# Context part of the first tower layer moved to stacked high/low FP32R operands, with staging in reused buffers and extra matmuls in the tail

A Trainium2 kernel in raw Bass, reviewed for correctness before it was run.

## The reference

~~~python
import numpy as np
import jax
import jax.numpy as jnp
def _softmax(x, axis=-1):
    return jax.nn.softmax(x, axis=axis)
def _gelu(x):
    return jax.nn.gelu(x, approximate=True)
def _silu(x):
    return jax.nn.silu(x)
def _sigmoid(x):
    return jax.nn.sigmoid(x)
def _layernorm(x, axis=-1, eps=1e-05):
    m = jnp.mean(x, axis=axis, keepdims=True)
    v = jnp.var(x, axis=axis, keepdims=True)
    return (x - m) / jnp.sqrt(v + eps)
def _scatter_add(tgt, idx, src, axis=0):
    return tgt.at[idx].add(src)
def _segment_sum(src, seg, n):
    return jax.ops.segment_sum(src, seg, n)
kernel_name = 'mk_dlrm_tower_d1_rec_r8_6bf48a'
def setup_inputs(seed: int=0):
    np.random.seed(seed)
    _w = jnp.asarray
    def _rec_inputs():
        import jax
        import jax.numpy as jnp
        _tk = jax.random.key(seed)
        dense_ctx = jax.random.normal(jax.random.fold_in(_tk, 190), (512, 16), jnp.float32)
        ids = jnp.stack([jax.random.randint(jax.random.fold_in(_tk, 200 + f), (512,), 0, v, jnp.int32) for f, v in enumerate([12500, 1000, 125000, 1000, 125000, 12500, 1000, 125000, 12500, 1000, 12500, 125000, 125000, 125000, 1250, 1000, 125000, 1000, 1250, 12500, 125000, 12500, 125000, 125000, 1000, 1000, 125000, 1000, 1250, 125000, 12500, 125000, 12500, 12500, 12500, 125000, 12500, 12500, 1000])], axis=1)
        tbl_0 = 0.05 * jax.random.normal(jax.random.fold_in(_tk, 500 + 0), (12500, 16), jnp.float32)
        tbl_1 = 0.05 * jax.random.normal(jax.random.fold_in(_tk, 500 + 1), (1000, 16), jnp.float32)
        tbl_2 = 0.05 * jax.random.normal(jax.random.fold_in(_tk, 500 + 2), (125000, 16), jnp.float32)
        tbl_3 = 0.05 * jax.random.normal(jax.random.fold_in(_tk, 500 + 3), (1000, 16), jnp.float32)
        tbl_4 = 0.05 * jax.random.normal(jax.random.fold_in(_tk, 500 + 4), (125000, 16), jnp.float32)
        tbl_5 = 0.05 * jax.random.normal(jax.random.fold_in(_tk, 500 + 5), (12500, 16), jnp.float32)
        tbl_6 = 0.05 * jax.random.normal(jax.random.fold_in(_tk, 500 + 6), (1000, 16), jnp.float32)
        tbl_7 = 0.05 * jax.random.normal(jax.random.fold_in(_tk, 500 + 7), (125000, 16), jnp.float32)
        tbl_8 = 0.05 * jax.random.normal(jax.random.fold_in(_tk, 500 + 8), (12500, 16), jnp.float32)
        tbl_9 = 0.05 * jax.random.normal(jax.random.fold_in(_tk, 500 + 9), (1000, 16), jnp.float32)
        tbl_10 = 0.05 * jax.random.normal(jax.random.fold_in(_tk, 500 + 10), (12500, 16), jnp.float32)
        tbl_11 = 0.05 * jax.random.normal(jax.random.fold_in(_tk, 500 + 11), (125000, 16), jnp.float32)
        tbl_12 = 0.05 * jax.random.normal(jax.random.fold_in(_tk, 500 + 12), (125000, 16), jnp.float32)
        tbl_13 = 0.05 * jax.random.normal(jax.random.fold_in(_tk, 500 + 13), (125000, 16), jnp.float32)
        tbl_14 = 0.05 * jax.random.normal(jax.random.fold_in(_tk, 500 + 14), (1250, 16), jnp.float32)
        tbl_15 = 0.05 * jax.random.normal(jax.random.fold_in(_tk, 500 + 15), (1000, 16), jnp.float32)
        tbl_16 = 0.05 * jax.random.normal(jax.random.fold_in(_tk, 500 + 16), (125000, 16), jnp.float32)
        tbl_17 = 0.05 * jax.random.normal(jax.random.fold_in(_tk, 500 + 17), (1000, 16), jnp.float32)
        tbl_18 = 0.05 * jax.random.normal(jax.random.fold_in(_tk, 500 + 18), (1250, 16), jnp.float32)
        tbl_19 = 0.05 * jax.random.normal(jax.random.fold_in(_tk, 500 + 19), (12500, 16), jnp.float32)
        tbl_20 = 0.05 * jax.random.normal(jax.random.fold_in(_tk, 500 + 20), (125000, 16), jnp.float32)
        tbl_21 = 0.05 * jax.random.normal(jax.random.fold_in(_tk, 500 + 21), (12500, 16), jnp.float32)
        tbl_22 = 0.05 * jax.random.normal(jax.random.fold_in(_tk, 500 + 22), (125000, 16), jnp.float32)
        tbl_23 = 0.05 * jax.random.normal(jax.random.fold_in(_tk, 500 + 23), (125000, 16), jnp.float32)
        tbl_24 = 0.05 * jax.random.normal(jax.random.fold_in(_tk, 500 + 24), (1000, 16), jnp.float32)
        tbl_25 = 0.05 * jax.random.normal(jax.random.fold_in(_tk, 500 + 25), (1000, 16), jnp.float32)
        tbl_26 = 0.05 * jax.random.normal(jax.random.fold_in(_tk, 500 + 26), (125000, 16), jnp.float32)
        tbl_27 = 0.05 * jax.random.normal(jax.random.fold_in(_tk, 500 + 27), (1000, 16), jnp.float32)
        tbl_28 = 0.05 * jax.random.normal(jax.random.fold_in(_tk, 500 + 28), (1250, 16), jnp.float32)
        tbl_29 = 0.05 * jax.random.normal(jax.random.fold_in(_tk, 500 + 29), (125000, 16), jnp.float32)
        tbl_30 = 0.05 * jax.random.normal(jax.random.fold_in(_tk, 500 + 30), (12500, 16), jnp.float32)
        tbl_31 = 0.05 * jax.random.normal(jax.random.fold_in(_tk, 500 + 31), (125000, 16), jnp.float32)
        tbl_32 = 0.05 * jax.random.normal(jax.random.fold_in(_tk, 500 + 32), (12500, 16), jnp.float32)
        tbl_33 = 0.05 * jax.random.normal(jax.random.fold_in(_tk, 500 + 33), (12500, 16), jnp.float32)
        tbl_34 = 0.05 * jax.random.normal(jax.random.fold_in(_tk, 500 + 34), (12500, 16), jnp.float32)
        tbl_35 = 0.05 * jax.random.normal(jax.random.fold_in(_tk, 500 + 35), (125000, 16), jnp.float32)
        tbl_36 = 0.05 * jax.random.normal(jax.random.fold_in(_tk, 500 + 36), (12500, 16), jnp.float32)
        tbl_37 = 0.05 * jax.random.normal(jax.random.fold_in(_tk, 500 + 37), (12500, 16), jnp.float32)
        tbl_38 = 0.05 * jax.random.normal(jax.random.fold_in(_tk, 500 + 38), (1000, 16), jnp.float32)
        _rk = jax.random.fold_in(_tk, 7)
        W_top1 = 0.05 * jax.random.normal(jax.random.fold_in(_tk, 801), (400, 512), jnp.float32)
        W_top2 = 0.0441942 * jax.random.normal(jax.random.fold_in(_tk, 802), (512, 256), jnp.float32)
        W_top3 = 0.0625 * jax.random.normal(jax.random.fold_in(_tk, 803), (256, 1), jnp.float32)
        b_top1 = jnp.zeros((512,), jnp.float32)
        b_top2 = jnp.zeros((256,), jnp.float32)
        return (dense_ctx, ids, tbl_0, tbl_1, tbl_2, tbl_3, tbl_4, tbl_5, tbl_6, tbl_7, tbl_8, tbl_9, tbl_10, tbl_11, tbl_12, tbl_13, tbl_14, tbl_15, tbl_16, tbl_17, tbl_18, tbl_19, tbl_20, tbl_21, tbl_22, tbl_23, tbl_24, tbl_25, tbl_26, tbl_27, tbl_28, tbl_29, tbl_30, tbl_31, tbl_32, tbl_33, tbl_34, tbl_35, tbl_36, tbl_37, tbl_38, W_top1, b_top1, W_top2, b_top2, W_top3)
    dense_ctx, ids, tbl_0, tbl_1, tbl_2, tbl_3, tbl_4, tbl_5, tbl_6, tbl_7, tbl_8, tbl_9, tbl_10, tbl_11, tbl_12, tbl_13, tbl_14, tbl_15, tbl_16, tbl_17, tbl_18, tbl_19, tbl_20, tbl_21, tbl_22, tbl_23, tbl_24, tbl_25, tbl_26, tbl_27, tbl_28, tbl_29, tbl_30, tbl_31, tbl_32, tbl_33, tbl_34, tbl_35, tbl_36, tbl_37, tbl_38, W_top1, b_top1, W_top2, b_top2, W_top3 = _rec_inputs()
    def _L0_rec_setup():
        import jax, jax.numpy as jnp
        import numpy as np
        B, F0, D = (512, 39, 16)
        CIN = [128, 128, 128]
        def _cin_layer(X0, Xi, W, b):
            H = W.shape[0]
            F0_, Fi = (X0.shape[1], Xi.shape[1])
            Wr = W.reshape(H, F0_, Fi)
            return jnp.einsum('hjk,bjd,bkd->bhd', Wr, X0, Xi) + b[None, :, None]
        key = jax.random.key(seed)
        ks = jax.random.split(key, 4)
        x = jax.random.normal(ks[0], (B, F0, D), dtype=jnp.float32)
        fields = [F0] + CIN
        inp = {'embedded_features': x}
        for i in range(len(CIN)):
            cin = F0 * fields[i]
            cout = fields[i + 1]
            kw = jax.random.fold_in(ks[1], i)
            inp[f'W{i}'] = jax.random.normal(kw, (cout, cin), dtype=jnp.float32) / np.sqrt(cin)
            inp[f'b{i}'] = jnp.zeros((cout,), dtype=jnp.float32)
        return inp
    _L0_rec_all = _L0_rec_setup()
    _L0_rec_in = {k: v for k, v in _L0_rec_all.items() if k in ('W0', 'b0', 'W1', 'b1', 'W2', 'b2')}
    del _L0_rec_all
    return {'dense_ctx': dense_ctx, 'ids': ids, 'tbl_0': tbl_0, 'tbl_1': tbl_1, 'tbl_2': tbl_2, 'tbl_3': tbl_3, 'tbl_4': tbl_4, 'tbl_5': tbl_5, 'tbl_6': tbl_6, 'tbl_7': tbl_7, 'tbl_8': tbl_8, 'tbl_9': tbl_9, 'tbl_10': tbl_10, 'tbl_11': tbl_11, 'tbl_12': tbl_12, 'tbl_13': tbl_13, 'tbl_14': tbl_14, 'tbl_15': tbl_15, 'tbl_16': tbl_16, 'tbl_17': tbl_17, 'tbl_18': tbl_18, 'tbl_19': tbl_19, 'tbl_20': tbl_20, 'tbl_21': tbl_21, 'tbl_22': tbl_22, 'tbl_23': tbl_23, 'tbl_24': tbl_24, 'tbl_25': tbl_25, 'tbl_26': tbl_26, 'tbl_27': tbl_27, 'tbl_28': tbl_28, 'tbl_29': tbl_29, 'tbl_30': tbl_30, 'tbl_31': tbl_31, 'tbl_32': tbl_32, 'tbl_33': tbl_33, 'tbl_34': tbl_34, 'tbl_35': tbl_35, 'tbl_36': tbl_36, 'tbl_37': tbl_37, 'tbl_38': tbl_38, 'W_top1': W_top1, 'b_top1': b_top1, 'W_top2': W_top2, 'b_top2': b_top2, 'W_top3': W_top3, 'L0_rec_W0': _L0_rec_in['W0'], 'L0_rec_b0': _L0_rec_in['b0'], 'L0_rec_W1': _L0_rec_in['W1'], 'L0_rec_b1': _L0_rec_in['b1'], 'L0_rec_W2': _L0_rec_in['W2'], 'L0_rec_b2': _L0_rec_in['b2']}
def reference(dense_ctx, ids, tbl_0, tbl_1, tbl_2, tbl_3, tbl_4, tbl_5, tbl_6, tbl_7, tbl_8, tbl_9, tbl_10, tbl_11, tbl_12, tbl_13, tbl_14, tbl_15, tbl_16, tbl_17, tbl_18, tbl_19, tbl_20, tbl_21, tbl_22, tbl_23, tbl_24, tbl_25, tbl_26, tbl_27, tbl_28, tbl_29, tbl_30, tbl_31, tbl_32, tbl_33, tbl_34, tbl_35, tbl_36, tbl_37, tbl_38, W_top1, b_top1, W_top2, b_top2, W_top3, L0_rec_W0, L0_rec_b0, L0_rec_W1, L0_rec_b1, L0_rec_W2, L0_rec_b2):
    import jax
    import jax.numpy as jnp
    def _L0_rec_ref(embedded_features, W0, b0, W1, b1, W2, b2):
        import jax, jax.numpy as jnp
        import numpy as np
        B, F0, D = (512, 39, 16)
        CIN = [128, 128, 128]
        def _cin_layer(X0, Xi, W, b):
            H = W.shape[0]
            F0_, Fi = (X0.shape[1], Xi.shape[1])
            Wr = W.reshape(H, F0_, Fi)
            return jnp.einsum('hjk,bjd,bkd->bhd', Wr, X0, Xi) + b[None, :, None]
        X0 = embedded_features
        Ws = [(W0, b0), (W1, b1), (W2, b2)]
        Xi = X0
        res = []
        for W, b in Ws:
            Xi = _cin_layer(X0, Xi, W, b)
            res.append(Xi.sum(axis=2))
        return jnp.concatenate(res, axis=1)
    e = jnp.stack([tbl_0[ids[:, 0]], tbl_1[ids[:, 1]], tbl_2[ids[:, 2]], tbl_3[ids[:, 3]], tbl_4[ids[:, 4]], tbl_5[ids[:, 5]], tbl_6[ids[:, 6]], tbl_7[ids[:, 7]], tbl_8[ids[:, 8]], tbl_9[ids[:, 9]], tbl_10[ids[:, 10]], tbl_11[ids[:, 11]], tbl_12[ids[:, 12]], tbl_13[ids[:, 13]], tbl_14[ids[:, 14]], tbl_15[ids[:, 15]], tbl_16[ids[:, 16]], tbl_17[ids[:, 17]], tbl_18[ids[:, 18]], tbl_19[ids[:, 19]], tbl_20[ids[:, 20]], tbl_21[ids[:, 21]], tbl_22[ids[:, 22]], tbl_23[ids[:, 23]], tbl_24[ids[:, 24]], tbl_25[ids[:, 25]], tbl_26[ids[:, 26]], tbl_27[ids[:, 27]], tbl_28[ids[:, 28]], tbl_29[ids[:, 29]], tbl_30[ids[:, 30]], tbl_31[ids[:, 31]], tbl_32[ids[:, 32]], tbl_33[ids[:, 33]], tbl_34[ids[:, 34]], tbl_35[ids[:, 35]], tbl_36[ids[:, 36]], tbl_37[ids[:, 37]], tbl_38[ids[:, 38]]], axis=1)
    z = _L0_rec_ref(e, L0_rec_W0, L0_rec_b0, L0_rec_W1, L0_rec_b1, L0_rec_W2, L0_rec_b2)
    z = z.reshape(z.shape[0], -1)
    h = jnp.concatenate([z, dense_ctx], axis=1)
    h = jnp.maximum(h @ W_top1 + b_top1, 0.0)
    h = jnp.maximum(h @ W_top2 + b_top2, 0.0)
    y = h @ W_top3
    return y
_drawn_inputs = setup_inputs
def setup_inputs(seed=0):
    import zlib
    import numpy as np
    out = dict(_drawn_inputs(seed))
    spreads = {'b_top1': (0.0, 0.1),
     'b_top2': (0.0, 0.1),
     'L0_rec_b0': (0.0, 0.1),
     'L0_rec_b1': (0.0, 0.1),
     'L0_rec_b2': (0.0, 0.1)}
    factors = {'tbl_0': 8.0,
     'tbl_1': 5.868,
     'tbl_2': 5.364,
     'tbl_3': 6.789,
     'tbl_4': 8.0,
     'tbl_5': 8.0,
     'tbl_6': 8.0,
     'tbl_7': 6.86,
     'tbl_8': 8.0,
     'tbl_9': 8.0,
     'tbl_10': 8.0,
     'tbl_11': 6.856,
     'tbl_12': 8.0,
     'tbl_13': 8.0,
     'tbl_14': 4.286,
     'tbl_15': 5.528,
     'tbl_16': 8.0,
     'tbl_17': 8.0,
     'tbl_18': 8.0,
     'tbl_19': 6.095,
     'tbl_20': 7.27,
     'tbl_21': 8.0,
     'tbl_22': 8.0,
     'tbl_23': 8.0,
     'tbl_24': 8.0,
     'tbl_25': 7.318,
     'tbl_26': 6.029,
     'tbl_27': 8.0,
     'tbl_28': 8.0,
     'tbl_29': 8.0,
     'tbl_30': 6.613,
     'tbl_31': 6.39,
     'tbl_32': 8.0,
     'tbl_33': 6.508,
     'tbl_34': 8.0,
     'tbl_35': 7.584,
     'tbl_36': 8.0,
     'tbl_37': 6.34,
     'tbl_38': 8.0,
     'L0_rec_W0': 3.206}
    for name, (base, spread) in spreads.items():
        noise = np.random.default_rng([zlib.crc32(name.encode()), seed]).standard_normal(out[name].shape)
        drawn = base * np.exp(spread * noise) if base else spread * noise
        out[name] = jnp.asarray(drawn.astype(out[name].dtype))
    for name, factor in factors.items():
        out[name] = (out[name] * factor).astype(out[name].dtype)
    return out
~~~

## The kernel before

This version passed the check below.

Parts that the change does not touch are left out, as marked.

~~~python
import concourse.bass as bass
from concourse import mybir
from contextlib import ExitStack
FP32 = mybir.dt.float32
FP32R = mybir.dt.float32r
INT32 = mybir.dt.int32
ALU = mybir.AluOpType
ACT = mybir.ActivationFunctionType
AX = mybir.AxisListType
B, F, D, H, CTX = 512, 39, 16, 128, 16
TOP1, TOP2 = 512, 256
BLOCK_B, MACRO_B, TILE_B = 128, 32, 8
BLOCKS = B // BLOCK_B
MACROS = BLOCK_B // MACRO_B
TILES = MACRO_B // TILE_B
COLS = MACRO_B * D
SHIFTS = (F + 1) // 2
STACK = 3
ROWS = STACK * F
GROUPS = -(-SHIFTS // STACK)
SHIFT = [[k + GROUPS * i for i in range(STACK)] for k in range(GROUPS)]
GROUP_ROWS = [F * sum(s < SHIFTS for s in SHIFT[k]) for k in range(GROUPS)]
XX_ROWS = ROWS + GROUPS - 1
Z_RING = 3
QUADS = 10
GATHERS = -(-MACRO_B // STACK)
GATHER_ROWS = [F * sum(c * GATHERS + g < MACRO_B for c in range(STACK)) for g in range(GATHERS)]
STAGE_COLS = [D * min(GATHERS, MACRO_B - c * GATHERS) for c in range(STACK)]
EMBS = 4
FIRST_PARTS = [range(0, 3), range(3, 6), range(6, 8), range(8, GATHERS)]
FIRST_G = [[(-((c - TILE_B * t) // STACK), -((c - TILE_B * (t + 1)) // STACK)) for c in range(STACK)]
           for t in range(TILES)]
FIRST_SAMPLES = [min(GATHERS, MACRO_B - c * GATHERS) for c in range(STACK)]
REP_COLS = 4 * F
F_X0, F_X0_OUT, F_PICK, F_PICK_OUT, F_XT_OUT, F_LAYER0, F_X1 = 0, 1, 3, 4, 5, 7, 7
F_G = 8
F_S_COLUMNS = 30
F_S_PAIR = [30 + k for k in range(GROUPS)]
F_S_ADD = [32 + k for k in range(GROUPS)]
F_S_X1, F_S_X1L, F_S_Z1 = 38, 39, 31
F_S_W0 = 16
WARM_UPS = 14
GATHER_ORDER = [(M, g) for M in range(2, MACROS * BLOCKS) for g in range(GATHERS)]
GATHER_QUOTA = [6, 5, 3, 4] + [3] * 4 + [3, 3, 3, 2] * (MACROS * BLOCKS - 2)
S_COLUMNS = 2
S_PAIR = [1 + 9 * k // 2 for k in range(GROUPS)]
S_HIGH = [s + 1 for s in S_PAIR]
S_LOW = [s + 3 for s in S_PAIR]
S_ADD = [s + 6 for s in S_PAIR]
SPLIT = (0, 2, 4, 6)
HALVES_RING = 2
S_Z1 = 1
Q_X2 = 7
Q_LAYER2 = 4
S_Z3, S_Z3_STEP, S_Z3_OUT, S_H1, S_H2, S_Y = 15, 5, 23, 26, 31, 35
QUAD_J = [list(range(36, 39))] + [list(range(4 * q, 4 * q + 4)) for q in reversed(range(9))]
SLOTS = TILES * QUADS
RING = 5
GJ = F + 1
C1 = TOP1 // 128
C2 = TOP2 // 128
W1_PARTS = 3
TILES_BLOCK = MACROS * TILES
CHAIN_TILE = 20
A_TILE = 5
SUM_TILE = 3
# ... lines 67 to 70 left out
def build(nc, table, ids, base_d, eye_d, w0_d, w1_d, w2_d, b1_d, cols_d, wt1_d, wt2_d, ctx_d, out):
    with ExitStack() as ctx:
        def sb(name, shape, dt=FP32):
            return ctx.enter_context(nc.sbuf_tensor(name, shape, dt))
        def bank(name):
            return ctx.enter_context(nc.psum_tensor(name, [128, 512], FP32))
        def sem(name):
            return ctx.enter_context(nc.semaphore(name))
        row_of = sb("row_of", [ROWS, MACROS * BLOCKS * GATHERS], INT32)
        base = sb("base", [ROWS, MACROS * BLOCKS * GATHERS], INT32)
        idx_all = sb("idx_all", [ROWS, MACROS * BLOCKS * GATHERS], INT32)
        emb = sb("emb", [ROWS, EMBS, GATHERS * D])
        xx = sb("xx", [XX_ROWS, 2, COLS])
# ... lines 84 to 87 left out
        w0 = sb("w0", [ROWS, GROUPS * H])
        w0h = sb("w0h", [ROWS, GROUPS * H], FP32R)
        w0l = sb("w0l", [ROWS, GROUPS * H], FP32R)
        w1h = sb("w1h", [H, F * H], FP32R)
        w1l = sb("w1l", [H, F * H], FP32R)
        w2 = sb("w2", [H, F, H])
        g_all = sb("g_all", [H, GJ, BLOCK_B])
        w1_raw = g_all[:, 0:F, :].rearrange("k j h -> k (j h)")
        b1 = sb("b1", [128, H])
        cols = sb("cols", [128, C1 + 2 * C2 + 2])
        b2d = sb("b2d", [128, 1])
        wt1 = sb("wt1", [128, 3, TOP1])
        wt1c = sb("wt1c", [128, TOP1])
        wt2 = sb("wt2", [128, C1, TOP2])
        ctxt = sb("ctxt", [128, B])
        fac_a = sb("fac_a", [ROWS, 2, COLS])
        fac_b = sb("fac_b", [ROWS, GROUPS, COLS])
        w0_parts = fac_b[:].rearrange("p k c -> p (k c)")[:, 0:2 * GROUPS * H].rearrange("p (a h) -> p a h", a=2)
        z0 = sb("z0", [ROWS, Z_RING, COLS])
        first_z0 = z0[:].rearrange("p r c -> p (r c)")[:, 0:GROUPS * 128].rearrange("p (k c) -> p k c", c=128)
        z0h = sb("z0h", [ROWS, HALVES_RING, COLS], FP32R)
        z0l = sb("z0l", [ROWS, HALVES_RING, COLS], FP32R)
        x1f = sb("x1f", [H, COLS])
        x1h = sb("x1h", [H, 2, COLS], FP32R)
        x1l = sb("x1l", [H, 2, COLS], FP32R)
        x0t = sb("x0t", [128, 2, TILES, GJ])
        bd = sb("bd", [128, 2, TILES, TILE_B, GJ])
        start = sb("start", [128, 2, 3, H])
        prod = sb("prod", [128, 2, 4, 4 * H])
        parts = sb("parts", [128, 2, 4, H, 2])
        chain = [parts[:, :, i // 2, :, i % 2] for i in range(4)]
        prod_sum = parts[:, :, 2:4].rearrange("p t a h i -> p t a i h")
        x2t = sb("x2t", [128, 2, H])
        z1 = sb("z1", [H, B])
        z2 = sb("z2", [H, BLOCK_B])
        z3 = sb("z3", [H, BLOCK_B])
        h1 = sb("h1", [128, C1, BLOCK_B])
        h2 = sb("h2", [128, C2, BLOCK_B])
        y = sb("y", [1, B])
        bt1 = [cols[:, c:c + 1] for c in range(C1)]
        bt2 = [cols[:, C1 + c:C1 + c + 1] for c in range(C2)]
        wt3 = [cols[:, C1 + C2 + c:C1 + C2 + c + 1] for c in range(C2)]
        b0 = cols[:, C1 + 2 * C2:C1 + 2 * C2 + 1]
        b2 = cols[:, C1 + 2 * C2 + 1:C1 + 2 * C2 + 2]
        p_u = [bank(f"p_u{i}") for i in range(RING)]
        p_x1 = bank("p_x1")
        p_g = bank("p_g")
        p_tower = bank("p_tower")
        idx_in = sem("idx_in")
        eye_set = sem("eye_set")
        eye_made = sem("eye_made")
        w0_in = sem("w0_in")
        w1_in = [sem(f"w1_in{i}") for i in range(W1_PARTS)]
        w2_in = sem("w2_in")
        b1_in = sem("b1_in")
        cols_in = sem("cols_in")
        tower_in = sem("tower_in")
        context_cleared = sem("context_cleared")
        idx_made = sem("idx_made")
        gathered = [sem(f"gathered{i}") for i in range(EMBS)]
        first_in = [sem(f"first_in{t}") for t in range(TILES)]
        rep_set = sem("rep_set")
        rep_made = sem("rep_made")
        rep_a_made = sem("rep_a_made")
        f_x0_full = sem("f_x0_full")
        f_x0_made = sem("f_x0_made")
        f_a_full = sem("f_a_full")
        f_b_full = sem("f_b_full")
        f_a_made = sem("f_a_made")
        f_xt_full = sem("f_xt_full")
        f_xt_made = sem("f_xt_made")
# ... lines 159 to 217 left out
        def _(sp):
            def spread(M, par):
# ... lines 220 to 238 left out
                for k in range(GROUPS):
                    need(sp, z0_made, GROUPS * (M - 2) + k + 1 if M > 1 else 0)
                    sp.dma_start(fac_b[0:GROUP_ROWS[k], k, :], xx[k:k + GROUP_ROWS[k], par, :]).then_inc(b_in[k], 16)
            def place_first_bd(t, done):
                for b in range(TILE_B):
                    sp.dma_start(bd[b * D:(b + 1) * D, 0, t:t + 2, b, :], x0t[b * D:(b + 1) * D, 0, t:t + 2, :]
                                 ).then_inc(done, 16)
            def place_bd(par):
                for b in range(TILE_B):
                    sp.dma_start(bd[b * D:(b + 1) * D, par, :, b, :], x0t[b * D:(b + 1) * D, par, :, :]
                                 ).then_inc(bd_in[par], 16)
            def load_tower():
                sp.dma_start(w2[:].rearrange("k j h -> k (j h)"), w2_d).then_inc(w2_in, 16)
                sp.dma_start(wt1[:], wt1_d[0:3 * 128, :].rearrange("(c p) n -> p c n", p=128)).then_inc(tower_in, 16)
                sp.wait_ge(context_cleared, 2)
                sp.dma_start(wt1c[0:CTX, :], wt1_d[3 * 128:3 * 128 + CTX, :]).then_inc(tower_in, 16)
                sp.dma_start(wt2[:], wt2_d.rearrange("(c p) n -> p c n", p=128)).then_inc(tower_in, 16)
                for c in range(STACK):
                    n, at = FIRST_SAMPLES[c], GATHERS * c
                    sp.dma_start(ctxt[0:CTX, c:MACRO_B:STACK], ctx_d[:, at:at + n], allow_slow_non_contiguous=True).then_inc(tower_in, 16)
                sp.dma_start(ctxt[0:CTX, MACRO_B:B], ctx_d[:, MACRO_B:B]).then_inc(tower_in, 16)
            def body(n, has_prev, has_next):
                for m in range(MACROS):
                    M = n * MACROS + m
                    if has_next or m < MACROS - 2:
                        spread(M + 2, m % 2)
                    elif m < MACROS - 1:
                        sp.wait_ge(z0_made, GROUPS * (M + 1))
                    if has_next or m < MACROS - 1:
                        need(sp, g_full, TILES * M)
                        place_bd((m + 1) % 2)
                    if M == 0:
                        load_tower()
# ... lines 272 to 278 left out
            for i in range(W1_PARTS):
                c = slice((W1_PARTS - 1 - i) * step, (W1_PARTS - i) * step)
                sp.dma_start(w1_raw[:, c], w1_d[:, c]).then_inc(w1_in[i], 16)
            sp.wait_ge(bd_cleared, 1)
# ... lines 283 to 292 left out
        def _(pool):
            def gather(M, g, landed):
                rows, e, at = GATHER_ROWS[g], M % EMBS, GATHERS * M + g
                nc.gpsimd.indirect_dma_start(
                    out=emb[0:rows, e, g * D:(g + 1) * D], out_offset=None, in_=table,
                    in_offset=bass.IndirectOffsetOnAxis(ap=idx_all[0:rows, at:at + 1], axis=0)).then_inc(landed, 16)
            def pairs(p, i):
                return prod[:, p, i, :].rearrange("p (a i h) -> p a i h", a=2, i=2)
            def body(n, has_prev, has_next):
                for tt in range(TILES_BLOCK):
                    T = n * TILES_BLOCK + tt
# ... lines 304 to 336 left out
        def _(act):
            def first_columns(t):
                act.wait_ge(f_x0_full, t + 1)
                nc.scalar.activation(first_x0[:, t * 128:(t + 1) * 128], p_x1[0:F, t * 128:(t + 1) * 128],
                                     ACT.Copy).then_inc(f_x0_made, 1)
            def first_factor(t):
                act.wait_ge(f_a_full, t + 1)
                nc.scalar.activation(fac_a[:, 0, t * 128:(t + 1) * 128], p_x1[0:ROWS, t * 128:(t + 1) * 128],
                                     ACT.Copy).then_inc(f_a_made, 1)
            def first_x0t(t):
                act.wait_ge(f_xt_full, t + 1)
                nc.scalar.activation(x0t[:, 0, t, 0:F], p_x1[:, t * 128:t * 128 + F], ACT.Copy).then_inc(f_xt_made, 1)
            def first_x1(t):
                c = slice(t * 128, (t + 1) * 128)
                act.wait_ge(f_l0_full, t + 1)
                nc.scalar.activation(x1f[:, c], p_x1[:, c], ACT.Identity, bias=b0).then_inc(f_x1f_made, 1)
                act.wait_ge(f_x1f_made, t + 1)
                nc.scalar.activation(x1h[:, 0, c], x1f[:, c], ACT.Copy).then_inc(f_x1h_made, 1)
            def evac_x0t(M, pair, par):
                act.wait_ge(xt_full, M)
# ... lines 357 to 361 left out
                nc.scalar.activation(x0t[:, par, :, 0:F],
                                     p_x1[:, 0:TILES * 2 * F].rearrange("p (t j) -> p t j", j=2 * F)[:, :, 0:F],
                                     ACT.Copy).then_inc(x0t_made, 1)
            def high_half(M, i):
                k, r = SPLIT[i], i % HALVES_RING
                rows = GROUP_ROWS[k]
                act.wait_ge(z0_made, GROUPS * (M - 1) + k + 1)
                halves_free(act, M, i)
                nc.scalar.activation(z0h[0:rows, r, :], z0[0:rows, k % Z_RING, :], ACT.Copy).then_inc(z0h_made, 1)
            def evac_x1(M):
                act.wait_ge(l0_added, GROUPS * M)
# ... lines 373 to 380 left out
            def make_x1h(M, par):
                act.wait_ge(x1f_made, M)
                need(act, u_full, SLOTS * (M - 1))
                nc.scalar.activation(x1h[:, par, :], x1f[:], ACT.Copy).then_inc(x1h_made, 1)
            def keep_g(T, tt):
                act.wait_ge(g_full, T + 1)
                nc.scalar.activation(g_all[:, :, TILE_B * tt:TILE_B * (tt + 1)],
                                     p_g[:, 0:TILE_B * GJ].rearrange("h (b j) -> h j b", j=GJ),
                                     ACT.Copy).then_inc(g_kept, 1)
            def scale_quad(T, tt, q):
                p, par, t = tt % 2, (tt // TILES) % 2, tt % TILES
                act.wait_ge(u_full, QUADS * T + q + 1)
                if q == 0:
                    need(act, chained, CHAIN_TILE * (T - 2) + 4)
                    dst = start[:, p].rearrange("p a h -> p (a h)")
                else:
                    need(act, summed, SUM_TILE * (T - 2) + 3)
                    dst = prod[:, p, q // 2 - 1, :]
                u = p_u[(QUADS * tt + q) % RING]
                for i, j in enumerate(QUAD_J[q]):
                    last = nc.scalar.activation(dst[:, i * H:(i + 1) * H], u[:, i * H:(i + 1) * H], ACT.Copy,
                                                scale=x0t[:, par, t, j:j + 1])
                last.then_inc(a_scaled, 1)
            def tower_z(n):
                act.wait_ge(g_kept, TILES_BLOCK * (n + 1))
                nc.scalar.activation(z2[:], g_all[:, F, :], ACT.Copy).then_inc(z3_made, 1)
                act.wait_ge(z3_full, n + 1)
                nc.scalar.activation(z3[:], p_tower[:, 0:BLOCK_B], ACT.Identity, bias=b2d[:]).then_inc(z3_made, 1)
            def tower_h1(n, p_h1):
                act.wait_ge(h1_full, n + 1)
                for c in range(C1):
                    nc.scalar.activation(h1[:, c, :], p_h1[:, c * BLOCK_B:(c + 1) * BLOCK_B], ACT.Relu,
                                         bias=bt1[c]).then_inc(h1_made, 1)
            def tower_h2(n):
                act.wait_ge(h2_full, n + 1)
                for c in range(C2):
                    nc.scalar.activation(h2[:, c, :], p_tower[:, c * BLOCK_B:(c + 1) * BLOCK_B], ACT.Relu,
                                         bias=bt2[c]).then_inc(h2_made, 1)
            def tail_h1():
                for c in range(C1):
                    act.wait_ge(tail_h1_full, c // 2 + 1)
                    nc.scalar.activation(h1[:, c, :], p_u[c // 2][:, c % 2 * BLOCK_B:(c % 2 + 1) * BLOCK_B], ACT.Relu,
                                         bias=bt1[c]).then_inc(tail_h1_made, 1)
            def tail_h2():
                for c in range(C2):
                    act.wait_ge(tail_h2_full, c + 1)
                    nc.scalar.activation(h2[:, c, :], p_u[2 + c][:, 0:BLOCK_B], ACT.Relu,
                                         bias=bt2[c]).then_inc(tail_h2_made, 1)
            def tower_y(n):
                act.wait_ge(y_full, n + 1)
                at = 0
                if n == 0:
                    for c in range(STACK):
                        nc.scalar.activation(y[0:1, at:at + FIRST_SAMPLES[c]], p_tower[0:1, c:MACRO_B:STACK], ACT.Copy)
                        at += FIRST_SAMPLES[c]
                nc.scalar.activation(y[0:1, BLOCK_B * n + at:BLOCK_B * (n + 1)], p_tower[0:1, at:BLOCK_B],
                                     ACT.Copy).then_inc(y_made, 1)
            def body(n, has_prev, has_next):
                for m in range(MACROS):
                    M = n * MACROS + m
# ... lines 441 to 443 left out
                    for s in range(SLOTS):
                        tt = m * TILES + s // QUADS
                        q = s % QUADS
                        T = n * TILES_BLOCK + tt
                        if M == 0 and s == F_S_W0:
                            act.wait_ge(w0_summed, 1)
                            nc.scalar.activation(w0h[:], w0[:], ACT.Copy).then_inc(w0h_made, 1)
                        if M == 0 and tt < TILES - 1:
                            if q == F_X0_OUT:
                                first_columns(tt + 1)
# ... lines 454 to 457 left out
                            if q == F_X1:
                                first_x1(tt + 1)
                        if prepares and s == (F_S_COLUMNS if M == 0 else S_COLUMNS):
                            evac_x0t(M + 1, n * (MACROS // 2) + (m + 1) // 2, (m + 1) % 2)
                        for i in range(len(SPLIT)):
                            if prepares and M > 0 and s == S_HIGH[SPLIT[i]]:
                                high_half(M + 1, i)
                        if prepares and s == (F_S_X1 if M == 0 else S_ADD[-1]):
                            evac_x1(M + 1)
                            make_x1h(M + 1, (m + 1) % 2)
                        if q == (F_G if T == 2 else Q_LAYER2) and T > 1:
                            if tt == 2:
                                need(act, z3_made, 2 * n)
                            keep_g(T - 2, (tt - 2) % TILES_BLOCK)
                        if has_prev and m == 0:
                            if s == S_Z3_OUT:
                                tower_z(n - 1)
                            if s == S_H1:
                                tower_h1(n - 1, p_tower)
                            if s == S_H2:
                                tower_h2(n - 1)
                            if s == S_Y:
                                tower_y(n - 1)
                        if q % 2 == 0:
                            scale_quad(T, tt, q)
            def w1_high(i):
                c = slice((W1_PARTS - 1 - i) * F * H // W1_PARTS, (W1_PARTS - i) * F * H // W1_PARTS)
                act.wait_ge(w1_in[i], 16)
                nc.scalar.activation(w1h[:, c], w1_raw[:, c], ACT.Copy).then_inc(w1h_made, 1)
            act.wait_ge(rep_made, 1)
            for i in range(STACK):
                at = -GROUPS * i % F
                nc.scalar.activation(rep_a[:, i * F:(i + 1) * F], rep[:, at:at + F], ACT.Copy).then_inc(rep_a_made, 1)
            act.wait_ge(cols_in, 16)
            nc.scalar.mul(b2d[:], b2, float(D)).then_inc(b2d_made, 1)
# ... lines 493 to 510 left out
        def _(dve):
            def first_products(t):
                c = slice(t * 128, (t + 1) * 128)
                dve.wait_ge(f_a_made, t + 1)
                need(dve, f_l0_full, t)
                for bank, ks in ((p_g, range(0, 4)), (p_tower, range(4, GROUPS))):
                    n = len(ks)
                    dve.wait_ge(f_b_full, 2 * t + (2 if ks[0] else 1))
                    nc.vector.tensor_tensor(out=first_z0[:, ks[0]:ks[0] + n, :],
                                            in0=bank[0:ROWS, 0:n * 128].rearrange("p (k c) -> p k c", c=128),
                                            in1=fac_a[:, 0:1, c].to_broadcast([ROWS, n, 128]),
                                            op=ALU.mult).then_inc(f_z_made, 1)
            def first_x1l(t):
                c = slice(t * 128, (t + 1) * 128)
                dve.wait_ge(f_x1h_made, t + 1)
                nc.vector.tensor_tensor(out=x1l[:, 0, c], in0=x1f[:, c], in1=x1h[:, 0, c].bitcast(FP32),
                                        op=ALU.subtract).then_inc(f_x1l_made, 1)
            def product(M, pair, par, k):
                rows = GROUP_ROWS[k]
                dve.wait_ge(a_in[par], 16 * STACK * (pair + par))
                dve.wait_ge(b_in[k], 16 * M)
                if M == 1:
                    dve.wait_ge(f_l0_full, TILES)
                need(dve, l0_added, GROUPS * (M - 1) + max(k - Z_RING + 1, 0))
                nc.vector.tensor_tensor(out=z0[0:rows, k % Z_RING, :], in0=fac_b[0:rows, k, :], in1=fac_a[0:rows, par, :],
                                        op=ALU.mult).then_inc(z0_made, 1)
            def low_half(M, i):
                k, r = SPLIT[i], i % HALVES_RING
                rows = GROUP_ROWS[k]
                dve.wait_ge(z0h_made, len(SPLIT) * (M - 2) + i + 1)
                halves_free(dve, M, i)
                nc.vector.tensor_tensor(out=z0l[0:rows, r, :], in0=z0[0:rows, k % Z_RING, :],
                                        in1=z0h[0:rows, r, :].bitcast(FP32), op=ALU.subtract).then_inc(z0l_made, 1)
            def make_x1l(M, par):
                dve.wait_ge(x1h_made, M)
                need(dve, u_full, SLOTS * (M - 1))
                nc.vector.tensor_tensor(out=x1l[:, par, :], in0=x1f[:], in1=x1h[:, par, :].bitcast(FP32),
                                        op=ALU.subtract).then_inc(x1l_made, 1)
            def sum_z1(M):
                if M == 0:
                    dve.wait_ge(f_x1f_made, TILES)
                else:
                    dve.wait_ge(x1f_made, M)
                nc.vector.tensor_reduce(out=z1[:, bass.ds(M * MACRO_B, MACRO_B)],
                                        in_=x1f[:].rearrange("h (b d) -> h b d", d=D),
                                        op=ALU.add, axis=AX.X).then_inc(z1_made, 1)
            def chain_quad(T, tt, q):
                p, par, t = tt % 2, (tt // TILES) % 2, tt % TILES
                k = q // 2
                dve.wait_ge(u_full, QUADS * T + q + 1)
                if k == 0:
                    dve.wait_ge(a_scaled, A_TILE * T + 1)
                    need(dve, x2_made, T - 1)
                u = p_u[(QUADS * tt + q) % RING]
                for i, j in enumerate(QUAD_J[q]):
                    if k == 0:
                        add = b1[:] if i == 0 else start[:, p, i - 1, :]
                    else:
                        add = chain[i][:, p]
                        dve.wait_ge(chained, CHAIN_TILE * T + 4 * (k - 1) + i + 1)
                    nc.vector.scalar_tensor_tensor(
                        out=chain[i][:, p], in0=u[:, i * H:(i + 1) * H], scalar=x0t[:, par, t, j:j + 1],
                        in1=add, op0=ALU.mult, op1=ALU.add).then_inc(chained, 1)
            def fold_x2(T, p):
                dve.wait_ge(chained, CHAIN_TILE * (T + 1))
                dve.wait_ge(summed, SUM_TILE * (T + 1))
                need(dve, g_full, T - 1)
                nc.vector.tensor_reduce(out=x2t[:, p, :], in_=parts[:, p].rearrange("p a h i -> p h a i"),
                                        op=ALU.add, axis=AX.XY).then_inc(x2_made, 1)
            def body(n, has_prev, has_next):
                for m in range(MACROS):
                    M = n * MACROS + m
                    prepares = has_next or m < MACROS - 1
                    if M > 0:
                        dve.wait_ge(x0t_made, M)
                    pairs = F_S_PAIR if M == 0 else S_PAIR
                    for s in range(SLOTS):
                        tt = m * TILES + s // QUADS
                        q = s % QUADS
                        T = n * TILES_BLOCK + tt
                        if M == 0 and tt < TILES - 1 and q == F_X1:
                            first_x1l(tt + 1)
                        if q == Q_X2 and (has_prev or tt > 0):
                            fold_x2(T - 1, (tt + 1) % 2)
                        if M == 0 and q == 0:
                            dve.wait_ge(f_xt_made, tt + 1)
                        if M == 0 and s == F_S_W0 + 2:
                            dve.wait_ge(w0h_made, 1)
                            nc.vector.tensor_tensor(out=w0l[:], in0=w0[:], in1=w0h[:].bitcast(FP32),
                                                    op=ALU.subtract).then_inc(w0l_made, 1)
                        if s == (F_S_Z1 if M == 0 else S_Z1):
                            sum_z1(M)
                        if M == 0 and tt < TILES - 1 and q == F_PICK_OUT:
                            first_products(tt + 1)
                        for k in range(GROUPS):
                            if prepares and s == pairs[k]:
                                product(M + 1, n * (MACROS // 2) + (m + 1) // 2, (m + 1) % 2, k)
                        for i in range(len(SPLIT)):
                            if prepares and M > 0 and s == S_LOW[SPLIT[i]]:
                                low_half(M + 1, i)
                        if prepares and s == (F_S_X1L if M == 0 else S_ADD[-1] + 1):
                            make_x1l(M + 1, (m + 1) % 2)
                        if q % 2 == 1:
                            chain_quad(T, tt, q)
            def w1_low(i):
                c = slice((W1_PARTS - 1 - i) * F * H // W1_PARTS, (W1_PARTS - i) * F * H // W1_PARTS)
                dve.wait_ge(w1h_made, i + 1)
                nc.vector.tensor_tensor(out=w1l[:, c], in0=w1_raw[:, c], in1=w1h[:, c].bitcast(FP32),
                                        op=ALU.subtract).then_inc(w1l_made, 1)
            nc.vector.memset(x0t[:], 1.0).then_inc(ones_set, 1)
            dve.wait_ge(idx_in, 32)
            nc.vector.tensor_tensor(out=idx_all[:], in0=row_of[:], in1=base[:], op=ALU.add).then_inc(idx_made, 1)
            nc.vector.memset(bd[:], 0.0).then_inc(bd_cleared, 1)
            nc.vector.memset(wt1c[:], 0.0).then_inc(context_cleared, 1)
            nc.vector.memset(ctxt[:], 0.0).then_inc(context_cleared, 1)
            dve.wait_ge(w0_in, 16)
            nc.vector.tensor_tensor(out=w0[:], in0=w0_parts[:, 0], in1=w0_parts[:, 1], op=ALU.add).then_inc(w0_summed, 1)
            first_products(0)
            w1_low(0)
            first_x1l(0)
            w1_low(1)
            w1_low(2)
            dve.wait_ge(b1_in, 16)
            over_blocks(body)
            T = TILES_BLOCK * BLOCKS - 1
            fold_x2(T, T % 2)
        @block.tensor
        def _(pe):
            def first_x0_rows(t):
# ... lines 640 to 650 left out
            def first_factors(t):
# ... lines 652 to 654 left out
                nc.tensor.matmul(p_x1[0:ROWS, t * 128:(t + 1) * 128], rep_a[:], x0,
                                 start=True, stop=True).then_inc(f_a_full, 1)
                for k in range(GROUPS):
                    o = p_g[0:ROWS, k * 128:(k + 1) * 128] if k < 4 else p_tower[0:ROWS, (k - 4) * 128:(k - 3) * 128]
# ... lines 659 to 661 left out
                pe.wait_ge(f_a_made, t + 1)
                nc.tensor.transpose(p_x1[:, t * 128:t * 128 + F], x0, eye[0:F, 0:F]).then_inc(f_xt_full, 1)
            def first_layer0(t):
                pe.wait_ge(f_xt_made, t + 1)
                for k in range(GROUPS):
                    if k in (0, 4):
                        pe.wait_ge(f_z_made, 2 * t + (2 if k else 1))
                    rows = GROUP_ROWS[k]
                    last = nc.tensor.matmul(p_x1[:, t * 128:(t + 1) * 128], w0[0:rows, k * H:(k + 1) * H],
# ... lines 671 to 682 left out
            def add_group(M, k):
# ... lines 684 to 690 left out
                if k in SPLIT and M > 1:
# ... lines 692 to 696 left out
                    pe.wait_ge(z0l_made, len(SPLIT) * (M - 2) + i + 1)
                    nc.tensor.matmul(p_x1[:], w0h[0:rows, h], zl, start=False, stop=final).then_inc(l0_added, 1)
                else:
                    pe.wait_ge(z0_made, GROUPS * (M - 1) + k + 1)
# ... lines 701 to 710 left out
            def quad(T, tt, q):
# ... lines 712 to 722 left out
                nc.tensor.matmul(u, xh, wl, start=False, stop=False)
                nc.tensor.matmul(u, xl, wh, start=False, stop=True).then_inc(u_full, 1)
            def layer2(T, tt, pair, par):
                t, p = tt % TILES, tt % 2
                pe.wait_ge(x2_made, T + 1)
                if T < 2:
                    pe.wait_ge(f_bd_in, 16 * TILE_B)
                    pe.wait_ge(f_z_made, 2 * TILES)
                else:
                    pe.wait_ge(bd_in[par], 16 * TILE_B * (pair + 1))
                need(pe, g_kept, T)
                nc.tensor.matmul(p_g[:, 0:TILE_B * GJ], x2t[:, p, :], bd[:, par, t].rearrange("p b j -> p (b j)"),
                                 start=True, stop=True).then_inc(g_full, 1)
            def tower_z3(n, j0, j1):
                if j0 == 0:
                    pe.wait_ge(g_kept, TILES_BLOCK * (n + 1))
                    pe.wait_ge(w2_in, 16)
                for j in range(j0, j1):
                    last = nc.tensor.matmul(p_tower[:, 0:BLOCK_B], w2[:, j, :], g_all[:, j, :],
                                            start=(j == 0), stop=(j == F - 1))
                if j1 == F:
                    last.then_inc(z3_full, 1)
            def tower_1_early(n, p_h1):
                pe.wait_ge(tower_in, 16 * (4 + STACK))
                pe.wait_ge(z1_made, MACROS * (n + 1))
                for c in range(C1):
                    o, h = p_h1[:, c * BLOCK_B:(c + 1) * BLOCK_B], slice(c * 128, (c + 1) * 128)
                    nc.tensor.matmul(o, wt1[:, 0, h], z1[:, bass.ds(BLOCK_B * n, BLOCK_B)], start=(c == 0), stop=False)
                    nc.tensor.matmul(o, wt1c[:, h], ctxt[:, bass.ds(BLOCK_B * n, BLOCK_B)], start=False, stop=False)
            def tower_1_late(n, p_h1):
                pe.wait_ge(z3_made, 2 * (n + 1))
                for c in range(C1):
                    o, h = p_h1[:, c * BLOCK_B:(c + 1) * BLOCK_B], slice(c * 128, (c + 1) * 128)
                    nc.tensor.matmul(o, wt1[:, 1, h], z2[:], start=False, stop=False)
                    last = nc.tensor.matmul(o, wt1[:, 2, h], z3[:], start=False, stop=(c == C1 - 1))
                last.then_inc(h1_full, 1)
            def tower_2(n):
                for i in range(C1):
                    pe.wait_ge(h1_made, C1 * n + i + 1)
                    for c in range(C2):
                        last = nc.tensor.matmul(p_tower[:, c * BLOCK_B:(c + 1) * BLOCK_B], wt2[:, i, c * 128:(c + 1) * 128],
                                                h1[:, i, :], start=(i == 0 and c == 0),
                                                stop=(i == C1 - 1 and c == C2 - 1))
                last.then_inc(h2_full, 1)
            def tower_3(n):
                pe.wait_ge(h2_made, C2 * (n + 1))
                for i in range(C2):
                    last = nc.tensor.matmul(p_tower[0:1, 0:BLOCK_B], wt3[i], h2[:, i, :], start=(i == 0), stop=(i == C2 - 1))
                last.then_inc(y_full, 1)
            def tail_1(part, z):
# ... lines 773 to 797 left out
            def body(n, has_prev, has_next):
                for m in range(MACROS):
                    M = n * MACROS + m
# ... lines 801 to 803 left out
                    for s in range(SLOTS):
                        tt = m * TILES + s // QUADS
                        q = s % QUADS
                        T = n * TILES_BLOCK + tt
# ... lines 808 to 822 left out
                        if has_prev and m == 0:
# ... lines 824 to 829 left out
                            if s == S_H2:
                                pe.wait_ge(h1_made, C1 * n)
                                tower_2(n - 1)
                            if s == S_Y:
# ... lines 834 to 837 left out
            for _ in range(WARM_UPS):
                nc.tensor.matmul(p_u[RING - 1][:, 0:192], ones[:, 0:128], ones[:, 128:320], start=True, stop=True)
            pe.wait_ge(eye_made, 1)
            pe.wait_ge(rep_made, 1)
# ... lines 842 to 845 left out
            first_layer0(0)
            over_blocks(body)
            n = BLOCKS - 1
            T = TILES_BLOCK * BLOCKS - 1
            pair = MACROS * BLOCKS // 2 - 1
            layer2(T - 1, TILES_BLOCK - 2, pair, 1)
            bank_free(T + 1, 0)
            bank_free(T + 1, 1)
            pe.wait_ge(z1_made, MACROS * BLOCKS)
            z_ctx = ctxt[:, bass.ds(BLOCK_B * n, BLOCK_B)]
            tail_1(0, z1[:, bass.ds(BLOCK_B * n, BLOCK_B)])
            tail_1(None, z_ctx)
            layer2(T, TILES_BLOCK - 1, pair, 1)
            tower_z3(n, 0, F)
            pe.wait_ge(z3_made, 2 * n + 1)
            tail_1(1, z2[:])
            pe.wait_ge(z3_made, 2 * n + 2)
            tail_1(2, z3[:])
            bank_free(T + 1, 2)
            bank_free(T + 1, 3)
            tail_2()
            tail_3()
def kernel(**inputs):
    import numpy as np
    import concourse.bacc as bacc
# ... lines 871 to 890 left out
    base = np.broadcast_to(np.tile(first_row, STACK)[:, None], ids.shape)
# ... lines 892 to 901 left out
    def declare(name, a):
        return nc.dram_tensor(name, a.shape, mybir.dt.from_np(a.dtype), kind="ExternalInput").ap()
    args = [declare(name, a) for name, a in arrays.items()]
    out = nc.dram_tensor("out", (B, 1), FP32, kind="ExternalOutput").ap()
# ... lines 906 to 909 left out
~~~

## The change

The context rows of `W_top1` and the dense context are split into FP32R high and low halves. They are stacked in four 32-partition strips, so one FP32R matmul over 112 rows gives all four cross products in place of a plain FP32 matmul. The raw values are staged in buffers that are idle at that point (`y_rows` and `h1`), and the halves are made by ScalarE and VectorE early in the second block. The tail also gets `TAIL_FILL` matmuls whose result is discarded, to keep TensorE busy while it waits for the last tile.

~~~diff
--- before.py
+++ after.py
@@ -41,8 +41,13 @@
 F_S_W0 = 16
 WARM_UPS = 14
 GATHER_ORDER = [(M, g) for M in range(2, MACROS * BLOCKS) for g in range(GATHERS)]
 GATHER_QUOTA = [6, 5, 3, 4] + [3] * 4 + [3, 3, 3, 2] * (MACROS * BLOCKS - 2)
+CTX_ROWS = 96 + CTX
+TAIL_FILL = 4
+S_CTX = [16, 18, 20, 22]
+CTX_HIGH = [0, 32, 0, 64]
+CTX_LOW = [64, 96, 32, 96]
 S_COLUMNS = 2
 S_PAIR = [1 + 9 * k // 2 for k in range(GROUPS)]
 S_HIGH = [s + 1 for s in S_PAIR]
 S_LOW = [s + 3 for s in S_PAIR]
@@ -96,11 +101,11 @@
         b1 = sb("b1", [128, H])
         cols = sb("cols", [128, C1 + 2 * C2 + 2])
         b2d = sb("b2d", [128, 1])
         wt1 = sb("wt1", [128, 3, TOP1])
-        wt1c = sb("wt1c", [128, TOP1])
+        wt1c = sb("wt1c", [CTX_ROWS, TOP1], FP32R)
         wt2 = sb("wt2", [128, C1, TOP2])
-        ctxt = sb("ctxt", [128, B])
+        ctxt = sb("ctxt", [CTX_ROWS, B], FP32R)
         fac_a = sb("fac_a", [ROWS, 2, COLS])
         fac_b = sb("fac_b", [ROWS, GROUPS, COLS])
         w0_parts = fac_b[:].rearrange("p k c -> p (k c)")[:, 0:2 * GROUPS * H].rearrange("p (a h) -> p a h", a=2)
         z0 = sb("z0", [ROWS, Z_RING, COLS])
@@ -122,9 +127,12 @@
         z2 = sb("z2", [H, BLOCK_B])
         z3 = sb("z3", [H, BLOCK_B])
         h1 = sb("h1", [128, C1, BLOCK_B])
         h2 = sb("h2", [128, C2, BLOCK_B])
-        y = sb("y", [1, B])
+        y_rows = sb("y_rows", [CTX, B])
+        y = y_rows[0:1, :]
+        wt1c_raw = y_rows[:]
+        ctxt_raw = h1[0:CTX, :, :].rearrange("p c b -> p (c b)")
         bt1 = [cols[:, c:c + 1] for c in range(C1)]
         bt2 = [cols[:, C1 + c:C1 + c + 1] for c in range(C2)]
         wt3 = [cols[:, C1 + C2 + c:C1 + C2 + c + 1] for c in range(C2)]
         b0 = cols[:, C1 + 2 * C2:C1 + 2 * C2 + 1]
@@ -142,8 +150,11 @@
         b1_in = sem("b1_in")
         cols_in = sem("cols_in")
         tower_in = sem("tower_in")
         context_cleared = sem("context_cleared")
+        context_in = sem("context_in")
+        context_high = sem("context_high")
+        context_low = sem("context_low")
         idx_made = sem("idx_made")
         gathered = [sem(f"gathered{i}") for i in range(EMBS)]
         first_in = [sem(f"first_in{t}") for t in range(TILES)]
         rep_set = sem("rep_set")
@@ -249,15 +260,14 @@
                                  ).then_inc(bd_in[par], 16)
             def load_tower():
                 sp.dma_start(w2[:].rearrange("k j h -> k (j h)"), w2_d).then_inc(w2_in, 16)
                 sp.dma_start(wt1[:], wt1_d[0:3 * 128, :].rearrange("(c p) n -> p c n", p=128)).then_inc(tower_in, 16)
-                sp.wait_ge(context_cleared, 2)
-                sp.dma_start(wt1c[0:CTX, :], wt1_d[3 * 128:3 * 128 + CTX, :]).then_inc(tower_in, 16)
+                sp.dma_start(wt1c_raw, wt1_d[3 * 128:3 * 128 + CTX, :]).then_inc(context_in, 16)
                 sp.dma_start(wt2[:], wt2_d.rearrange("(c p) n -> p c n", p=128)).then_inc(tower_in, 16)
                 for c in range(STACK):
                     n, at = FIRST_SAMPLES[c], GATHERS * c
-                    sp.dma_start(ctxt[0:CTX, c:MACRO_B:STACK], ctx_d[:, at:at + n], allow_slow_non_contiguous=True).then_inc(tower_in, 16)
-                sp.dma_start(ctxt[0:CTX, MACRO_B:B], ctx_d[:, MACRO_B:B]).then_inc(tower_in, 16)
+                    sp.dma_start(ctxt_raw[:, c:MACRO_B:STACK], ctx_d[:, at:at + n], allow_slow_non_contiguous=True).then_inc(context_in, 16)
+                sp.dma_start(ctxt_raw[:, MACRO_B:B], ctx_d[:, MACRO_B:B]).then_inc(context_in, 16)
             def body(n, has_prev, has_next):
                 for m in range(MACROS):
                     M = n * MACROS + m
                     if has_next or m < MACROS - 2:
@@ -400,15 +410,21 @@
                 for i, j in enumerate(QUAD_J[q]):
                     last = nc.scalar.activation(dst[:, i * H:(i + 1) * H], u[:, i * H:(i + 1) * H], ACT.Copy,
                                                 scale=x0t[:, par, t, j:j + 1])
                 last.then_inc(a_scaled, 1)
+            def context_high_half(i):
+                raw, half = (wt1c_raw, wt1c) if i < 2 else (ctxt_raw, ctxt)
+                act.wait_ge(context_in, 16 * (2 + STACK))
+                act.wait_ge(context_cleared, 2)
+                nc.scalar.activation(half[CTX_HIGH[i]:CTX_HIGH[i] + CTX, :], raw, ACT.Copy).then_inc(context_high, 1)
             def tower_z(n):
                 act.wait_ge(g_kept, TILES_BLOCK * (n + 1))
                 nc.scalar.activation(z2[:], g_all[:, F, :], ACT.Copy).then_inc(z3_made, 1)
                 act.wait_ge(z3_full, n + 1)
                 nc.scalar.activation(z3[:], p_tower[:, 0:BLOCK_B], ACT.Identity, bias=b2d[:]).then_inc(z3_made, 1)
             def tower_h1(n, p_h1):
                 act.wait_ge(h1_full, n + 1)
+                act.wait_ge(context_low, 4)
                 for c in range(C1):
                     nc.scalar.activation(h1[:, c, :], p_h1[:, c * BLOCK_B:(c + 1) * BLOCK_B], ACT.Relu,
                                          bias=bt1[c]).then_inc(h1_made, 1)
             def tower_h2(n):
@@ -468,8 +484,10 @@
                         if q == (F_G if T == 2 else Q_LAYER2) and T > 1:
                             if tt == 2:
                                 need(act, z3_made, 2 * n)
                             keep_g(T - 2, (tt - 2) % TILES_BLOCK)
+                        if M == MACROS and s in S_CTX:
+                            context_high_half(S_CTX.index(s))
                         if has_prev and m == 0:
                             if s == S_Z3_OUT:
                                 tower_z(n - 1)
                             if s == S_H1:
@@ -545,8 +563,16 @@
                 dve.wait_ge(x1h_made, M)
                 need(dve, u_full, SLOTS * (M - 1))
                 nc.vector.tensor_tensor(out=x1l[:, par, :], in0=x1f[:], in1=x1h[:, par, :].bitcast(FP32),
                                         op=ALU.subtract).then_inc(x1l_made, 1)
+            def context_low_half(i):
+                raw, half = (wt1c_raw, wt1c) if i < 2 else (ctxt_raw, ctxt)
+                high = 0
+                dve.wait_ge(context_high, 2 * (i // 2) + 1)
+                dve.wait_ge(context_in, 16 * (2 + STACK))
+                nc.vector.tensor_tensor(out=half[CTX_LOW[i]:CTX_LOW[i] + CTX, :], in0=raw,
+                                        in1=half[high:high + CTX, :].bitcast(FP32), op=ALU.subtract
+                                        ).then_inc(context_low, 1)
             def sum_z1(M):
                 if M == 0:
                     dve.wait_ge(f_x1f_made, TILES)
                 else:
@@ -609,8 +635,10 @@
                             if prepares and M > 0 and s == S_LOW[SPLIT[i]]:
                                 low_half(M + 1, i)
                         if prepares and s == (F_S_X1L if M == 0 else S_ADD[-1] + 1):
                             make_x1l(M + 1, (m + 1) % 2)
+                        if M == MACROS and s in S_CTX:
+                            context_low_half(S_CTX.index(s))
                         if q % 2 == 1:
                             chain_quad(T, tt, q)
             def w1_low(i):
                 c = slice((W1_PARTS - 1 - i) * F * H // W1_PARTS, (W1_PARTS - i) * F * H // W1_PARTS)
@@ -620,10 +648,10 @@
             nc.vector.memset(x0t[:], 1.0).then_inc(ones_set, 1)
             dve.wait_ge(idx_in, 32)
             nc.vector.tensor_tensor(out=idx_all[:], in0=row_of[:], in1=base[:], op=ALU.add).then_inc(idx_made, 1)
             nc.vector.memset(bd[:], 0.0).then_inc(bd_cleared, 1)
-            nc.vector.memset(wt1c[:], 0.0).then_inc(context_cleared, 1)
-            nc.vector.memset(ctxt[:], 0.0).then_inc(context_cleared, 1)
+            nc.vector.memset(wt1c[:].bitcast(FP32), 0.0).then_inc(context_cleared, 1)
+            nc.vector.memset(ctxt[:].bitcast(FP32), 0.0).then_inc(context_cleared, 1)
             dve.wait_ge(w0_in, 16)
             nc.vector.tensor_tensor(out=w0[:], in0=w0_parts[:, 0], in1=w0_parts[:, 1], op=ALU.add).then_inc(w0_summed, 1)
             first_products(0)
             w1_low(0)
@@ -742,13 +770,17 @@
                                             start=(j == 0), stop=(j == F - 1))
                 if j1 == F:
                     last.then_inc(z3_full, 1)
             def tower_1_early(n, p_h1):
-                pe.wait_ge(tower_in, 16 * (4 + STACK))
+                pe.wait_ge(tower_in, 16 * 2)
+                pe.wait_ge(context_high, 4)
+                pe.wait_ge(context_low, 4)
                 pe.wait_ge(z1_made, MACROS * (n + 1))
                 for c in range(C1):
                     o, h = p_h1[:, c * BLOCK_B:(c + 1) * BLOCK_B], slice(c * 128, (c + 1) * 128)
                     nc.tensor.matmul(o, wt1[:, 0, h], z1[:, bass.ds(BLOCK_B * n, BLOCK_B)], start=(c == 0), stop=False)
+                for c in range(C1):
+                    o, h = p_h1[:, c * BLOCK_B:(c + 1) * BLOCK_B], slice(c * 128, (c + 1) * 128)
                     nc.tensor.matmul(o, wt1c[:, h], ctxt[:, bass.ds(BLOCK_B * n, BLOCK_B)], start=False, stop=False)
             def tower_1_late(n, p_h1):
                 pe.wait_ge(z3_made, 2 * (n + 1))
                 for c in range(C1):
@@ -854,8 +886,10 @@
             pe.wait_ge(z1_made, MACROS * BLOCKS)
             z_ctx = ctxt[:, bass.ds(BLOCK_B * n, BLOCK_B)]
             tail_1(0, z1[:, bass.ds(BLOCK_B * n, BLOCK_B)])
             tail_1(None, z_ctx)
+            for _ in range(TAIL_FILL):
+                nc.tensor.matmul(p_tower[:, 0:BLOCK_B], w2[:, 0, :], g_all[:, 0, :], start=True, stop=True)
             layer2(T, TILES_BLOCK - 1, pair, 1)
             tower_z3(n, 0, F)
             pe.wait_ge(z3_made, 2 * n + 1)
             tail_1(1, z2[:])
~~~

## The check

The check is the build for the chip, then a run in the instruction-level simulator with its race detector on. The run must end, and the outputs must be finite and agree with the reference within bounds. The ways it can end:

A. it passes
B. a data race: two accesses to the same memory (SBUF, PSUM or DRAM) that nothing orders, a PSUM bank conflict among them
C. a semaphore race: a wait that different increments can meet, or an increment or clear that is not ordered with a wait and can change what the wait sees
D. deadlock or hang: instructions wait on each other for ever, whether the build finds the cycle, the simulator stops, or the run times out
E. NaN or inf turns up in an output or on the way
F. wrong values: finite, but they differ from the reference by more than the check allows
G. a read of memory that was never written or still holds another tile's data, or an access out of bounds
H. the build refuses the kernel: no space, an operand or instruction that the hardware rules do not allow, or a check of the builder such as low-precision accumulation
I. the chip stops the program with an error

## The review, before the run

**Strip layout: safe.** `CTX_HIGH = [0, 32, 0, 64]` and `CTX_LOW = [64, 96, 32, 96]` give these strips:
- Weights: high, high, low, low at partitions 0, 32, 64, 96.
- Context: high, low, high, low at the same partitions.

The contraction is therefore (Wh+Wl)(Ch+Cl). The gap rows 16–31, 48–63 and 80–95 are zero from the two memsets. `high = 0` looks odd but is right, because strip 0 holds the high half in both tensors. It also starts both SBUF inputs of the subtract in the same quadrant, as the Trainium skill (VectorE: DVE Perf Modes) asks.

**Semaphore counts: safe.**
- `context_in` gets one weight load, three strided loads and one remainder: 5 × 16 = 80 = `16 * (2 + STACK)`.
- `tower_in` keeps `wt1` and `wt2`: 32 = `16 * 2`.
- `context_high` and `context_low` each reach 4.
- `2 * (i // 2) + 1` asks for 1 before the weight subtracts and 3 before the context subtracts. Those are exactly the increments that follow the writes to strip 0.

**Reused staging: safe.** `ctxt_raw` lies in `h1`, and 4 × 128 columns equal `B`. The first overwrite is `tower_h1(0)`, which now has `act.wait_ge(context_low, 4)`, so both VectorE reads are finished. ScalarE's own reads come earlier on its queue, and `h1_full` follows PE's wait for `context_high` 4. `wt1c_raw` shares row 0 with `y`, and `tower_y(0)` comes after that same wait. ScalarE waits for `context_cleared` 2 before it writes over the memset.

**Deadlock: none found.** ScalarE and VectorE work at slots 16–22 of macro 4. The tower bank still holds z3 until `S_Z3_OUT` = 23, so PE should reach `tower_1_early` only after that. Neither engine waits there for a later PE slot.

**Accumulation: safe.** Only c = 0 starts the bank. The other z1 matmuls find clear bits and overwrite, and the context matmuls, now in a second loop, add. The fills leave junk in `p_tower`, but `tower_z3` restarts it at j = 0. The last ScalarE read of that bank, `tower_y(2)`, precedes many `g_kept` increments that PE has already waited for.

**Build rules: small doubt.** The zeros enter FP32R tensors through `.bitcast(FP32)` memsets. A strict check on the producers of FP32R operands could object. Partition starts are multiples of 32.

**Least trusted: the fill operand.** The line is `nc.tensor.matmul(p_tower[:, 0:BLOCK_B], w2[:, 0, :], g_all[:, 0, :], ...)`. It reads all 128 columns of row j = 0 of `g_all`. In the tail T = 63, and the order on PE is:
1. `layer2(62)` waits for `g_kept` ≥ 62 and raises `g_full` to 63.
2. Two `bank_free` calls, the `z1_made` wait and two `tail_1` calls follow.
3. The four fills run.
4. `layer2(63)` waits for `g_kept` ≥ 63.

In its loop ScalarE runs `keep_g(T - 2, ...)`, so the loop ends with `keep_g(61)`. `keep_g(62)` comes after the loop and waits only for `g_full` ≥ 63, which `layer2(62)` has already given. It writes `g_all[:, :, 112:120]` for every j, j = 0 included.

No edge runs from that write to the fills, since the `g_kept` 63 wait stands behind them. No edge runs from the fills to that write, since its trigger was raised before them. Banks 0 and 1 were last used by quads 5 and 6 of tile 63. ScalarE consumes those before its loop ends, so by the ring arithmetic `bank_free` does not cover `keep_g(62)`. `z1_made` comes from VectorE and is older still. `keep_g(63)` is ordered, because `layer2(63)` follows the fills on PE.

The values read do not matter, since the product is thrown away. The read and the write still touch the same bytes with nothing between them. The old code first read `g_all` in `tower_z3(n, 0, F)`, after its wait for `g_kept` 64. Only a wait hidden in the parts of `tail_1` not shown could close this.

Chances: A 16%, B 68%, C 1%, D 3%, E 1%, F 2%, G 2%, H 6%, I 1%.

Forecast: B

## The result

The version failed with a data race.

~~~text
RaceCondition: Single-core race (core 0)
WRITE(g_all) without proper synchronization with prior op READ(g_all) which is PE instruction #2557, but this WRITE is only synchronized with PE instructions through #2545.
Prior Instruction I-11695 :  PE Matmult out=[dt.float32@p_tower_set:[[512, 128], [1, 128]]] in=[dt.float32@g_all_set:[[5120, 128], [1, 128]], dt.float32@w2_set:[[4992, 128], [1, 128]]] start_tensor_calc=True stop_tensor_calc=True tile_size=(128, 128) tile_position=(0, 0) 
Current Instruction I-4199 : ACT Activation wait:S[g_full]>=63 out=[dt.float32@g_all_set+112:[[5120, 128], [128, 40], [1, 8]]] in=[dt.float32@p_g_set:[[512, 128], [1, 40], [40, 8]], 0, 1, 0] func=ActivationFunctionType.Copy  update:S[g_kept]++1
~~~

## The repair

A later version passed the same check. Against the failing version:

~~~diff
--- before.py
+++ after.py
@@ -882,19 +882,19 @@
             pair = MACROS * BLOCKS // 2 - 1
             layer2(T - 1, TILES_BLOCK - 2, pair, 1)
             bank_free(T + 1, 0)
             bank_free(T + 1, 1)
             pe.wait_ge(z1_made, MACROS * BLOCKS)
             z_ctx = ctxt[:, bass.ds(BLOCK_B * n, BLOCK_B)]
             tail_1(0, z1[:, bass.ds(BLOCK_B * n, BLOCK_B)])
             tail_1(None, z_ctx)
             for _ in range(TAIL_FILL):
-                nc.tensor.matmul(p_tower[:, 0:BLOCK_B], w2[:, 0, :], g_all[:, 0, :], start=True, stop=True)
+                nc.tensor.matmul(p_tower[:, 0:BLOCK_B], wt1[:, 0, 0:128], z1[:, 0:BLOCK_B], start=True, stop=True)
             layer2(T, TILES_BLOCK - 1, pair, 1)
             tower_z3(n, 0, F)
             pe.wait_ge(z3_made, 2 * n + 1)
             tail_1(1, z2[:])
             pe.wait_ge(z3_made, 2 * n + 2)
             tail_1(2, z3[:])
             bank_free(T + 1, 2)
             bank_free(T + 1, 3)
             tail_2()
~~~

## Why

**The fault.** The `TAIL_FILL` loop added to the tail runs `nc.tensor.matmul(p_tower[:, 0:BLOCK_B], w2[:, 0, :], g_all[:, 0, :], start=True, stop=True)`. It reads all 128 columns of row j = 0 of `g_all` while ScalarE still has columns of the last block to write there.

**Reading the message.** The waiting instruction is an ACT Activation with `wait:S[g_full]>=63` and output `g_all_set+112:[[5120, 128], [128, 40], [1, 8]]`. In `keep_g`, the wait is `act.wait_ge(g_full, T + 1)`, so T = 62. The offset is `TILE_B * tt` = 112, so tt = 14, and 48 + 14 is again 62. It writes 40 rows j of 8 columns, row j = 0 included.

The prior read is a PE matmul on `g_all` and `w2` into `p_tower` with start and stop both True. `tower_z3` uses the same kinds of operand, but there start goes with j = 0 and stop with j = 38. Only a fill fits.

**Order on each engine.** On PE, with T = 63 in the tail:

1. `layer2(T - 1, ...)` waits for `g_kept` ≥ 62, and its matmul raises `g_full` to 63.
2. The `bank_free` calls, the `z1_made` wait and the first two `tail_1` calls follow.
3. The fills read `g_all`.
4. `layer2(T, ...)` waits for `g_kept` ≥ 63.

ScalarE's loop calls `keep_g(T - 2, ...)` and ends at tile 61. The copy for tile 62 carries the wait `g_full` ≥ 63, which step 1 satisfies. Nothing makes it wait for step 3, and the wait in step 4 comes too late to put it before step 3. Read and write can fall in either order. The tool says so: the write is synchronised with PE only through #2545, and the read is #2557.

In the version before, PE's first tail read of `g_all` in the lines shown was `tower_z3(n, 0, F)`, whose wait is `g_kept` ≥ 64.

**The repair.** One line changes: the fill's operands become `wt1[:, 0, 0:128]` and `z1[:, 0:BLOCK_B]`.

- The new moving operand `z1` is written by `sum_z1`, once for each of 16 macros. The line `pe.wait_ge(z1_made, MACROS * BLOCKS)` stands ahead of the fills on PE, so every write has finished and none follows.
- `wt1` is loaded once by DMA. `tower_1_early` has the wait `pe.wait_ge(tower_in, 16 * 2)`; the line that calls it in the loop is left out.

This is a cure and not a silencing: the fills still run, into the same bank, and the conflicting read is gone. The change away from `g_all` is what removes the reported race. The change away from `w2` is not called for by the message; keeping `w2` with `z1` is not run.

**Not involved.** The strip layout, the FP32R halves, the staging in `y_rows` and `h1`, the three new `context_*` semaphores, the split loop in `tower_1_early` and the fills' output in `p_tower` all stand unchanged in the version that passed.

**Not settled.** The bodies of `tail_1` and `bank_free` and ScalarE's lines after its loop are left out, so which of the four fills is #2557 cannot be counted from the printed code.

## On a chip

Harm to the output is unlikely: nothing in the code shown reads the fills' products, and `tower_z3` restarts the same `p_tower` region with `start=(j == 0)`, which by the Trainium skill (PSUM — Partial Sum Buffer) clears the bits and overwrites the data. The overlap of read and write could happen on a chip too, but by the code shown the value it can spoil is that discarded result. This rests on the code and that page; no chip run is shown.

## The review in hindsight

The review forecast B and named the line, the buffer and the very write the tool reported. The deciding step was to ask for an edge in both directions: "since the `g_kept` 63 wait stands behind them" and "since its trigger was raised before them". Setting `keep_g(62)`'s wait of 63 against `layer2(62)`'s increment gave the same tile and the same columns, 112 to 119, as the message.

There is one real slip in the supporting argument. The review says of quads 5 and 6 of tile 63 that "ScalarE consumes those before its loop ends". Quad 5 is odd, and `if q % 2 == 1:` gives it to VectorE's `chain_quad`; only quad 6 goes to ScalarE through `if q % 2 == 0:`. The conclusion holds: the tool reports the read and the write as unordered.

The review also named `tail_1` as the only place where a hidden wait could be. The body of `bank_free` is left out as well, and was covered only by the ring arithmetic.

## What to carry to other kernels

A filler instruction whose result is thrown away still reads its operands, and those reads need the same ordering as any other. When such work is added, look up every writer of each operand, earlier and later, and check for each one that a wait ahead of the filler on its own engine covers it, or that an edge holds the writer back until the filler is done. An operand whose final write has already been waited for, as `z1` here, leaves no such write open; the memory the filler writes needs its own check.
